# A change to a kernel

A Trainium2 kernel in raw Bass. Each change is traced through the code before it is run; then its result is given, and at the end why.

## The inputs

From the reference program:

~~~python
kernel_name = 'mk_conv_preact_d2_conv_nchw256_r4_45886f'
~~~

The reference program's inputs, by name, type and shape:

~~~text
x: float32 [8, 64, 16, 16]
L0_conv_W_qkv: float32 [256, 64]
L0_conv_b_qkv: float32 [256]
L0_conv_W1: float32 [32, 64]
L0_conv_b1: float32 [32]
L0_conv_W2: float32 [64, 32]
L0_conv_b2: float32 [64]
L0_conv_Wp: float32 [64, 64]
L0_conv_bp: float32 [64]
L1_conv_w_om: float32 [108, 64, 3, 3]
L1_conv_b_om: float32 [108]
L1_conv_w_dcn: float32 [64, 64, 3, 3]
~~~

## The kernel

This version passes the check below. Parts that the changes do not touch are left out, as marked.

~~~python
import concourse.bass as bass
from concourse import mybir
from contextlib import ExitStack
B, C, H, W = 8, 64, 16, 16
HW = H * W
HALVES = 2
J = B // HALVES
P = HALVES * C
N = J * HW
ALL = B * HW
TAPS = 9
PH, PW = H + 2, W + 2
HEADS, HD = 8, 8
SCALE = float(HD) ** -0.5
EPS = 1e-5
GC = 2
DG = 4
CG = C // DG
PAIRS = (TAPS + 1) // 2
OM = 3 * DG * TAPS
ND = DG * TAPS
STACK = 3 * ND
STRIP = 2
# ... lines 24 to 26 left out
ROWS = STRIP + 2 * REACH
QUARTERS = ROWS // 2
SHIFTS = 7
CENTER = SHIFTS // 2
FIRST_ROW = -(1 + REACH) - ROWS * CENTER
SROWS = H + 2 * (1 + REACH)
TROWS = ROWS * (SHIFTS - 1) + SROWS
BANK = 512
HF = HW // 2
CHUNKS = 3
TC = TAPS // CHUNKS
CONV = [0, 1, 2, 3]
TAPSTEPS = 6
POOL_TAPS = 3
STEPS = TAPS
T = B * STEPS
WIDE = QUARTERS * HW
RING = 12
UNITS = T // 2
HX = 6
LEAD = 3
SIDE = STRIPS // 2
SP = STRIP * W
DX = DG * W
# ... lines 51 to 56 left out
MSLOT = 3 * BANK + 3 * HW
# ... lines 58 to 61 left out
PAIRS_AT = {(0, 1): (5, 4), (0, 2): (6, 4), (0, 3): (7, 4), (0, 4): (8, 4),
# ... lines 63 to 73 left out
def seventh(i, m):
    at = i * STEPS + m - 1
# ... lines 76 to 84 left out
def bass_local_attention_then_deformable_conv(nc, x, cf, wom, sel16, rows16, out):
    fp32, bf16, fp16 = mybir.dt.float32, mybir.dt.bfloat16, mybir.dt.float16
# ... lines 87 to 89 left out
    AX = mybir.AxisListType
    KEPT = [("gnp", P), ("gnd", P), ("ident", P), ("wfin", PAIRS * C), ("fold", C), ("bias", 8), ("table", 5)]
    ATTENTION = [("wqkv", 4 * P), ("w1", P), ("w2", P), ("wp", P), ("headsum", 2 * 32)]
    with ExitStack() as ctx:
        def sb(name, shape, dt=fp32):
            return ctx.enter_context(nc.sbuf_tensor(name, shape, dt))
        def sem(name):
            return ctx.enter_context(nc.semaphore(name))
        def views(words, *names):
            out_, at = {}, 0
# ... lines 100 to 102 left out
            assert at <= words.shape[1], (at, words.shape)
            return out_
        kept = sb("kept", [P, sum(n for _, n in KEPT)])
        cst = views(kept, *KEPT)
        gnp, gnd, ident, bias = (cst[k] for k in ("gnp", "gnd", "ident", "bias"))
        bcast = sb("bcast", [P, (2 * DG + 2 * J) * P], fp16)
        by_rows = sb("by_rows", [P, 2 * QUARTERS * P], fp16)
        selx = sb("selx", [STACK + 2, TAPS * P], bf16)
        own = sb("own_group", [P, DG])
        shiftbias = sb("shiftbias", [P, SHIFTS])
        sely = sb("s_sely", [STACK + 2, PAIRS * P], bf16)
        selm = sb("s_selm", [STACK + 2, 3 * P + 3 * C], bf16)
        wa = sb("wa", [P, 3 * C])
# ... lines 116 to 121 stand in the diff
        pair = sb("pair", [P, 4 * J])
        gap2 = sb("gap2", [P, J])
        vareps = sb("vareps", [P, J])
        rstd = sb("rstd", [P, J])
        PAD = J * PH * PW
        vals = sb("vals_attw", [P, 3 * 6 * C])
        cst.update(views(vals, *ATTENTION))
        attw = vals[:, 0:sum(n for _, n in ATTENTION)]
        conv_words = sb("conv_staged", [P, TAPSTEPS * OM + 2 * PAD])
        v = views(conv_words, ("womt", TAPSTEPS * OM), ("dup0", PAD), ("dup1", PAD))
        womt, dup = v["womt"], [v["dup0"], v["dup1"]]
        x_words = sb("x_parts", [P, 2 * N + P + 3 * BANK + BANK])
# ... lines 134 to 140 left out
        prod = smp[:, 0:TAPS * N]
        ATT = [("pooled", N), ("q", N), ("chans", N), ("hidden", N), ("img", PAD), ("kpad", PAD), ("hsum", J * PH * W),
               ("gate", N), ("att", N), ("vpad", PAD), ("dlog", TAPS * HF), ("lmax", HF), ("den", HF)]
        window_words = sb("windows_attention", [P, max(len(PAIRROWS) * P + 2 * MSLOT, sum(n for _, n in ATT))])
        v = views(window_words, *ATT)
        pooled, q, chans, hidden, img, kpad, hsum, gate, att, vpad, dlog, lmax, den = (v[k] for k, _ in ATT)
        v = views(window_words, ("xs", len(PAIRROWS) * P), ("masks", 2 * MSLOT))
        xs, masks = v["xs"], v["masks"]
        INSIDE = (SROWS - 2 * STRIP) * DX
        homes = [smp[:, 0:INSIDE], smp[:, STEPS * WIDE - WIDE:][:, 0:INSIDE], xs[:, len(INNER) * P:][:, 0:INSIDE],
                 x_words[:, N:N + INSIDE]]
# ... lines 152 to 158 stand in the diff
        amax = sb("amax", [OM, len(CONV) + 1])
        far = sb("far", [1, 2])
        choice = sb("choice", [1, 1], i32)
        ybias = sb("ybias", [P, 1])
        x2seq = sb("x2seq", [C, ALL])
        ps = ctx.enter_context(nc.psum_tensor("ps", [P, 8 * BANK], fp32))
        def bank(i, n=1):
            return ps[:, i * BANK:(i + n) * BANK]
        def images(t, w=HW):
            return t[:, :].rearrange("p (j n) -> p j n", j=J)
        def padded(t):
            return t[:, :].rearrange("p (j r c) -> p j r c", j=J, r=PH)
        def shifted(t, tap):
            return padded(t)[:, :, tap // 3:tap // 3 + H, tap % 3:tap % 3 + W]
        def halfimages(ap, c):
            return grid(ap)[:, 2 * c:2 * c + 2]
        def grid(ap):
            return ap.rearrange("p (j r c) -> p j r c", j=J, r=H)
        def group_mask(rows):
            return own[:, :].unsqueeze(1).unsqueeze(3).to_broadcast([P, rows, DG, W])
        def staged_image(j):
            return staged[:, j * SROWS * DX:(j + 1) * SROWS * DX].rearrange("p (r d x) -> p r d x", r=SROWS, d=DG)
        def by_matrix(a, quarter):
            at = a * QUARTERS + quarter
            return by_rows[:, at * P:(at + 1) * P]
# ... lines 184 to 189 stand in the diff
            at = c % 2 * MSLOT
            if k < 3:
                return masks[:, at + k * BANK:at + (k + 1) * BANK]
            return masks[:, at + 3 * BANK + (k - 3) * HW:at + 3 * BANK + (k - 2) * HW]
        def mask_of(i, part):
            c, side_ = divmod(i, 2)
            at = c % 2 * MSLOT
            if part < 2:
                m = masks[:, at:at + 3 * BANK].rearrange("p (k i n) -> p k i n", k=3, i=2)[:, :, side_, part * HF:(part + 1) * HF]
            else:
                m = masks[:, at + 3 * BANK:at + MSLOT].rearrange("p (k i n) -> p k i n", k=3, i=2)[:, :, side_]
            return m.rearrange("p k (s n) -> p s k n", n=SP)
        s_x = [sem("s_x0"), sem("s_x1")]
        s_cst, s_wom, s_sel, s_rows = sem("s_cst"), sem("s_wom"), sem("s_sel"), sem("s_rows")
        s_zero = sem("s_zero")
        s_bn = sem("s_bn")
# ... lines 206 to 215 stand in the diff
        s_x2, s_x2seq = sem("s_x2"), sem("s_x2seq")
        s_tall, s_dup0, s_dup1 = sem("s_tall"), sem("s_dup0"), sem("s_dup1")
        s_conv, s_omraw, s_om, s_parts = (sem(n) for n in ("s_conv", "s_omraw", "s_om", "s_parts"))
        s_stack = {k: [sem(f"s_{k}stack{n}") for n in range(len(CONV))] for k in "xym"}
        s_amaxed = sem("s_amaxed")
        s_amax, s_amaxT, s_choice = sem("s_amax"), sem("s_amaxT"), sem("s_choice")
        s_byrows = sem("s_byrows")
        s_staged, s_ybias, s_shiftbias = sem("s_staged"), sem("s_ybias"), sem("s_shiftbias")
        s_tr, s_xsa, s_xsd = sem("s_tr"), sem("s_xsa"), sem("s_xsd")
        s_mb, s_mask = sem("s_mb"), sem("s_mask")
        s_sely, s_absy, s_hiy, s_uy, s_loy = (sem(n) for n in ("s_sely", "s_absy", "s_hiy", "s_uy", "s_loy"))
        s_selx, s_absx, s_hatx = (sem(n) for n in ("s_selx", "s_absx", "s_hatx"))
        s_by, s_mult, s_chunk, s_vals, s_fin, s_acc = (sem(n) for n in (
            "s_by", "s_mult", "s_chunk", "s_vals", "s_fin", "s_acc"))
        s_settled = sem("s_settled")
        s_half, s_y, s_out = sem("s_half"), sem("s_y"), sem("s_out")
        PER = {s_selx: UNITS, s_absx: UNITS, s_hatx: UNITS, s_by: T, s_mult: T, s_chunk: CHUNK * B, s_vals: VALS * B, s_fin: B,
               s_acc: B, s_half: B, s_sely: 3 * B, s_absy: 3 * B, s_hiy: 3 * B, s_uy: 2 * 3 * B, s_loy: 3 * B,
               s_mb: SLICES * len(CONV), s_mask: SLICES * len(CONV), s_tr: groups(None), s_xsa: (groups(None) + 1) // 2,
               s_xsd: groups(None) // 2}
        FEWER = {s_tr: 4, s_xsa: 2, s_xsd: 2}
        def reach(eng, signal, n, it):
            if not isinstance(it, int):
                eng.wait_ge(signal, it * PER[signal] - FEWER.get(signal, 0) + n)
            elif n > 0:
                eng.wait_ge(signal, n)
# ... lines 242 to 251 stand in the diff
            for c in range(2):
                sp.dma_start(xin[:, c * BANK:(c + 1) * BANK], x[:, c * BANK:(c + 1) * BANK]).then_inc(s_x[c], 16)
            sp.dma_start(bcast[:, 2 * DG * P:], sel16["bcast"][:, 3 * DG * P:]).then_inc(s_bcast, 16)
            sp.dma_start(womt[:, :], wom).then_inc(s_wom, 16)
            sp.dma_start(selx[:, :].bitcast(u16), sel16["selx"]).then_inc(s_selxd, 16)
            sp.dma_start(bcast[:, 0:2 * DG * P], sel16["bcast"][:, DG * P:3 * DG * P]).then_inc(s_byd, 16)
            sp.dma_start(sely[:, :].bitcast(u16), sel16["sely"]).then_inc(s_sel, 16)
            for k in range(3):
                for a in range(2):
                    sp.dma_start(selm[:, k * P + a * C:k * P + (a + 1) * C].bitcast(u16).rearrange("p (d c) -> p d c", d=DG),
                                 mask_columns(sel16["selm"], 3 * a + k)).then_inc(s_sel, 16)
                sp.dma_start(selm[:, 3 * P + k * C:3 * P + (k + 1) * C].bitcast(u16).rearrange("p (d c) -> p d c", d=DG),
# ... lines 264 to 277 left out
            for i in range(B):
                sp.wait_ge(s_y, i + 1)
                sp.dma_start(in_order(out, i), result[:, i * HW:(i + 1) * HW]).then_inc(s_out, 16)
# ... lines 281 to 283 left out
            with sp.If(passes > 1):
                for i in range(B):
                    sp.wait_ge(s_y, B + i + 1)
                    sp.dma_start(in_order(out, i), result[:, i * HW:(i + 1) * HW]).then_inc(s_out, 16)
                sp.wait_ge(s_out, 2 * 16 * B)
        @block.gpsimd
        def _(pool):
            nc.gpsimd.memset(img[:, :], 0.0).then_inc(s_zero, 1)
            nc.gpsimd.memset(hsum[:, :], 0.0).then_inc(s_zero, 1)
            nc.gpsimd.memset(minushalf[:, :], -0.5).then_inc(s_zero, 1)
            nc.gpsimd.memset(kpad[:, :], 0.0).then_inc(s_zero, 1)
            nc.gpsimd.memset(vpad[:, :], 0.0).then_inc(s_zero, 1)
            nc.gpsimd.memset(wb[:, :], 0.0).then_inc(s_wzero, 1)
            nc.gpsimd.memset(dup[0], 0.0).then_inc(s_zero, 1)
            nc.gpsimd.memset(dup[1], 0.0).then_inc(s_zero, 1)
# ... lines 299 to 311 stand in the diff
                dst = by_rows[:, a * QUARTERS * P:(a + 1) * QUARTERS * P].rearrange("p (r d x) -> p r d x", r=ROWS, d=DG)
                nc.gpsimd.tensor_copy(dst, src).then_inc(s_byrows, 1)
            pool.wait_ge(s_ev, 8)
            for t in range(2):
                pool.wait_ge(s_pbcopy, t + 1)
                nc.gpsimd.tensor_tensor(grid(prod[:, t * N:(t + 1) * N]), grid(prod[:, t * N:(t + 1) * N]),
# ... lines 318 to 324 stand in the diff
            nc.gpsimd.tensor_tensor(rstd[:, :], vareps[:, :], minushalf[:, :], ALU.pow).then_inc(s_rstd, 1)
            def stage(j, shift):
                rows = images(tall)[:, j, bass.ds(shift * (ROWS * W), SROWS * W)].rearrange("p (r x) -> p r x", r=SROWS)
                nc.gpsimd.tensor_tensor(staged_image(j), rows.unsqueeze(2).to_broadcast([P, SROWS, DG, W]), group_mask(SROWS),
                                        ALU.mult).then_inc(s_staged, 1)
            def low_y(i, e, it):
                k, w = 3 * i + e, YW[e]
                d = disty[C:P, k % 2 * BANK:k % 2 * BANK + w]
                hi = haty[i % 2][C:P, e * BANK:e * BANK + w]
# ... lines 334 to 338 left out
                nc.gpsimd.tensor_scalar(d, d, -1.0, 1.0, ALU.add, ALU.mult).then_inc(s_uy, 1)
                reach(pool, s_uy, 2 * k + 2, it)
                nc.gpsimd.tensor_tensor(hi, d, hi, ALU.add).then_inc(s_loy, 1)
# ... lines 342 to 357 left out
                    sampling(it)
        @block.scalar
        def _(act):
            act.dma_start(kept[:, :], cf[:, 0:kept.shape[1]]).then_inc(s_kept, 16)
            act.dma_start(attw, cf[:, kept.shape[1]:]).then_inc(s_cst, 16)
            act.wait_ge(s_kept, 16)
            act.wait_ge(s_zero, 5)
            nc.scalar.copy(by_tap[:, :].rearrange("p (a d c) -> p a d c", a=2, d=DG),
                           ident.rearrange("p (d a c) -> p a d c", a=2, d=DG)).then_inc(s_perm, 1)
# ... lines 367 to 374 stand in the diff
            nc.scalar.copy(wa3[lower, 1], swapped[lower, 0]).then_inc(s_wfin, 1)
            nc.scalar.copy(wa3[upper, 0:3:2], straight[upper, 1:3]).then_inc(s_wfin, 1)
            nc.scalar.copy(wa3[upper, 1], swapped[upper, 2]).then_inc(s_wfin, 1)
            nc.scalar.copy(wb3[lower, 0:3:2, 0], straight[lower, 3:5]).then_inc(s_wfin, 1)
# ... lines 379 to 416 stand in the diff
            nc.scalar.copy(shifted(dup[1], 4)[0:C], source).then_inc(s_dup1, 1)
            nc.scalar.copy(shifted(dup[1], 3)[C:P], source).then_inc(s_dup1, 1)
            def offsets(n):
                act.wait_ge(s_conv, n + 1)
                if n >= 2:
                    act.wait_ge(s_amaxed, n - 1)
                o = om[:, n % 2 * BANK:(n % 2 + 1) * BANK]
                nc.scalar.activation(o, bank(4 + n % 2 * 2)[0:OM], ACT.Identity, bias=bias[0:OM, 7:8]).then_inc(s_omraw, 1)
                act.wait_ge(s_omraw, n + 1)
                nc.scalar.activation(o[0:ND], o[0:ND], ACT.Tanh, scale=0.5).then_inc(s_om, 1)
            def window_out(g, it, src):
                reach(act, s_tr, g + 1, it)
                nc.scalar.copy(xs[:, g * BANK:(g + 1) * BANK], bank(src)).then_inc(s_xsa, 1)
            def mask_out(c, k, it):
# ... lines 431 to 433 left out
                nc.scalar.copy(mask_slice(c, k), bank(7)[:, 0:BANK if k < 3 else HW]).then_inc(s_mask, 1)
            def distance_y(i, e, it):
# ... lines 436 to 439 left out
                if isinstance(it, int):
                    nc.scalar.activation(d, bank(7)[:, 0:w], ACT.Abs).then_inc(s_absy, 1)
                else:
                    nc.scalar.activation(d, bank(7)[:, 0:w], ACT.Abs, bias=ybias[:, :]).then_inc(s_absy, 1)
                reach(act, s_absy, k + 1, it)
                reach(act, s_by, STEPS * (i - 1), it)
                nc.scalar.activation(haty[i % 2][:, e * BANK:e * BANK + w], d, ACT.Relu, bias=1.0,
                                     scale=-1.0).then_inc(s_hiy, 1)
            def hat_x(v, it):
# ... lines 449 to 451 left out
                nc.scalar.activation(h, bank(5), ACT.Abs).then_inc(s_absx, 1)
                reach(act, s_absx, v + 1, it)
                nc.scalar.activation(h, h, ACT.Relu, bias=1.0, scale=-1.0).then_inc(s_hatx, 1)
# ... lines 455 to 472 left out
            for i in range(3):
                act.dma_start(stack["x"][i * ND:(i + 1) * ND, 0:BANK], parts[2 * ND:3 * ND, 0, i]).then_inc(s_stack["x"][0], 16)
# ... lines 475 to 496 left out
        def _(dve):
            chain = [0]
            def link(ins):
                chain[0] += 1
                ins.then_inc(s_dve, 1)
                dve.wait_ge(s_dve, chain[0])
            def norm_stats(src, j):
                for i in (j, j + 1):
                    nc.vector.bn_stats(halfstat[:, 6 * i:6 * i + 6], src[:, i * HW:(i + 1) * HW]).then_inc(s_bn, 1)
# ... lines 506 to 509 left out
            def norm(src, n):
# ... lines 511 to 515 left out
                nc.vector.scalar_tensor_tensor(vareps[:, :], gap2[:, :], EPS, var, ALU.add, ALU.add).then_inc(s_eps, 1)
# ... lines 517 to 524 left out
            dve.wait_ge(s_zero, 2)
            norm(xin, 1)
            for j in range(J):
                ins = normalise(shifted(img, 4)[:, j], xin, j)
            link(ins)
            for c in range(2):
                im = padded(img)[:, 2 * c:2 * c + 2]
                hs = hsum[:, :].rearrange("p (j r c) -> p j r c", j=J, r=PH)[:, 2 * c:2 * c + 2]
                mid = hs[:, :, 1:H + 1, :]
                po = halfimages(pooled[:, :], c)
                link(nc.vector.tensor_tensor(mid, im[:, :, 1:H + 1, 0:W], im[:, :, 1:H + 1, 1:W + 1], ALU.add))
                link(nc.vector.tensor_tensor(mid, mid, im[:, :, 1:H + 1, 2:W + 2], ALU.add))
                link(nc.vector.tensor_tensor(po, hs[:, :, 0:H, :], hs[:, :, 1:H + 1, :], ALU.add))
                nc.vector.tensor_tensor(po, po, hs[:, :, 2:H + 2, :], ALU.add).then_inc(s_pool, 1)
            dve.wait_ge(s_kept, 16)
            nc.vector.tensor_reduce(own[:, :], ident.rearrange("p (h d c) -> p d h c", h=HALVES, d=DG), AX.XY,
                                    ALU.add).then_inc(s_own, 1)
# ... lines 542 to 552 stand in the diff
            d3 = dlog[:, :].rearrange("p (t n) -> p t n", t=TAPS)
            link(nc.vector.tensor_reduce(lmax[:, :], logits.rearrange("p t n -> p n t"), AX.X, ALU.max))
            for k in range(CHUNKS):
# ... lines 556 to 587 stand in the diff
                nc.vector.tensor_tensor(att[:, cols], bank(2 + c), gate[:, cols], ALU.mult).then_inc(s_attn, 1)
            for c in range(2):
                cols = slice(c * BANK, (c + 1) * BANK)
                dve.wait_ge(s_proj, c + 1)
                nc.vector.scalar_tensor_tensor(x2[:, cols], bank(c), bias[:, 6:7], xin[:, cols], ALU.add,
                                               ALU.add).then_inc(s_x2, 1)
            for c in range(2):
# ... lines 595 to 607 stand in the diff
            def stage(j):
                dve.wait_ge(s_tall, j + 1)
                rows = images(tall)[:, j, (ROWS * CENTER + STRIP) * W:(ROWS * CENTER + SROWS - STRIP) * W]
                rows = rows.rearrange("p (r x) -> p r x", x=W).unsqueeze(2).to_broadcast([P, SROWS - 2 * STRIP, DG, W])
                nc.vector.tensor_tensor(homes[j].rearrange("p (r d x) -> p r d x", d=DG, x=W), rows,
                                        group_mask(SROWS - 2 * STRIP), ALU.mult).then_inc(s_staged, 1)
            dve.wait_ge(s_own, 1)
            for j in range(2):
                stage(j)
            dve.wait_ge(s_x2seq, 16 * HALVES)
            dve.wait_ge(s_dup0, 2)
            def offset_part(n, step):
# ... lines 620 to 631 left out
                elif step == 3:
                    nc.vector.tensor_tensor(part[2], rest, part[1], ALU.subtract).then_inc(s_parts, 1)
# ... lines 634 to 636 left out
            def window_out(g, it, src):
                reach(dve, s_tr, g + 1, it)
                nc.vector.tensor_copy(xs[:, g * BANK:(g + 1) * BANK], bank(src)).then_inc(s_xsd, 1)
            def multiply(t, it):
# ... lines 641 to 649 left out
                rows = bank(t % 2 * 2, 2)[:, 0:WIDE].rearrange("p (q n) -> p q n", n=HW)
                cols = hx[:, t // 2 % HX * BANK + t % 2 * HW:][:, 0:HW]
                nc.vector.tensor_tensor(pairs, rows, cols.unsqueeze(1).to_broadcast([P, QUARTERS, HW]),
                                        ALU.mult).then_inc(s_mult, 1)
            def values(i, part, it):
# ... lines 655 to 661 left out
                sums = bank(6 if part == 1 else 4)[:, 0:w].rearrange("p (s k n) -> p s k n", k=3, n=SP)
                dst = vals[:, part * w:(part + 1) * w].rearrange("p (s k n) -> p s k n", k=3, n=SP)
                nc.vector.tensor_tensor(dst, sums, mask_of(i, part), ALU.mult).then_inc(s_vals, 1)
            def accumulate(i, it):
# ... lines 666 to 671 left out
                else:
                    nc.vector.tensor_tensor(a, lower, a, ALU.add).then_inc(s_half, 1)
                    reach(dve, s_half, i + 1, it)
                nc.vector.tensor_tensor(a, upper, a, ALU.add).then_inc(s_acc, 1)
            def finish(i, n):
                if n == 1:
                    dve.wait_ge(s_acc, i + 1)
                nc.vector.scalar_tensor_tensor(result[:, i * HW:(i + 1) * HW], acc[:, i * HW:(i + 1) * HW], 0.0,
                                               in_order(x2seq, i), ALU.max, ALU.add).then_inc(s_y, 1)
            def farthest():
# ... lines 682 to 685 left out
                nc.vector.tensor_scalar(choice[0:1, 0:1], far[0:1, 1:2], 1.0, None, ALU.add).then_inc(s_choice, 1)
# ... lines 687 to 743 left out
        def _(pe):
            def pair_stats(n):
                pe.wait_ge(s_stats, n * J)
                nc.tensor.matmul(bank(7)[:, 0:2 * J], gnp, meanvar[:, :], start=True, stop=True)
                nc.tensor.matmul(bank(7)[:, 2 * J:4 * J], gnd, meanvar[:, :], start=True, stop=True).then_inc(s_pair, 1)
            def dense(dst, w, src, c, signal):
                nc.tensor.matmul(bank(dst + c), w, src[:, c * BANK:(c + 1) * BANK], start=True, stop=True).then_inc(signal, 1)
            def keep_warm(products):
                for _ in range(products):
                    nc.tensor.matmul(bank(3), ident, kept[:, 0:BANK], start=True, stop=True)
# ... lines 754 to 770 stand in the diff
                else:
                    pe.wait_ge(s_prodpool, n)
                for part in range(2):
                    for j in (2 * c, 2 * c + 1):
                        ins = nc.tensor.matmul(ps[32 * j:32 * j + 32, t * HF:(t + 1) * HF],
                                               cst["headsum"][:, 32 * part:32 * part + 32],
                                               prod[:, t * N + j * HW + part * HF:][:, 0:HF], start=(part == 0),
                                               stop=(part == 1), skip_group_check=True)
                ins.then_inc(s_log, 1)
            mine = TAPS - POOL_TAPS
            for c in range(2):
                for k in range(POOL_TAPS):
# ... lines 783 to 800 stand in the diff
                    ins = nc.tensor.matmul(bank(2 + c), ident, prod[:, t * N + c * BANK:][:, 0:BANK],
# ... lines 802 to 824 stand in the diff
                dense(0, cst["wp"], att, c, s_proj)
            keep_warm(2)
            pair_stats(2)
            keep_warm(4)
            def convolve(n, k):
                h, j = n // 2, n % 2 * 2
                ky, single = divmod(k, 2)
                if k == 0:
                    if h == 0:
                        pe.wait_ge(s_dup0, n + 1)
# ... lines 835 to 838 left out
                ins = nc.tensor.matmul(bank(4 + n % 2 * 2)[0:OM], womt[:, k * OM:(k + 1) * OM],
                                       shifted(dup[h], 3 * ky + 2 * single)[:, j:j + 2], start=(k == 0),
                                       stop=(k == TAPSTEPS - 1))
                if k == TAPSTEPS - 1:
                    ins.then_inc(s_conv, 1)
            def windows(g, it, dst):
                settled(pe, it)
                for k in range(4):
                    j, odd, m = PAIRROWS[4 * g + k]
                    if isinstance(it, int):
                        at = (STRIP * (m - 1) + odd) * DX
                        rows = homes[j][:, at:at + STRIP * DX]
                    else:
                        at = (j * SROWS + STRIP * m + odd) * DX
                        rows = staged[:, at:at + STRIP * DX]
                    ins = nc.tensor.transpose(bank(dst)[:, k * P:(k + 1) * P], rows, ident)
                ins.then_inc(s_tr, 1)
# ... lines 856 to 860 left out
            def spread_mask(c, k, it):
# ... lines 862 to 864 left out
                if k < 3:
                    nc.tensor.matmul(bank(7), selm[:, k * P:(k + 1) * P], src, start=True, stop=True).then_inc(s_mb, 1)
                    return
                w = selm[:, 3 * P + (k - 3) * C:3 * P + (k - 2) * C]
                for half in range(2):
                    ins = nc.tensor.matmul(bank(7)[half * C:(half + 1) * C, 0:HW], w,
                                           src.rearrange("p (i h n) -> p h i n", i=2, h=2)[:, half], start=True, stop=True)
                ins.then_inc(s_mb, 1)
            def select_y(i, e, it):
                if isinstance(it, int) and e == 0 and i % 2 == 0:
                    pe.wait_ge(s_stack["y"][i // 2], 16 * 3)
                for k in range(YW[e] // HW):
                    p = 2 * e + k
                    ins = nc.tensor.matmul(bank(7)[:, k * HW:(k + 1) * HW], sely[:, p * P:(p + 1) * P],
                                           stack["y"][:, i * HW:(i + 1) * HW], start=True, stop=True)
                ins.then_inc(s_sely, 1)
            def select_x(v, it):
# ... lines 882 to 884 left out
                for k in range(2):
                    i, tap = divmod(2 * v + k, STEPS)
                    ins = nc.tensor.matmul(bank(5)[:, k * HW:(k + 1) * HW], selx[:, tap * P:(tap + 1) * P],
                                           stack["x"][:, i * HW:(i + 1) * HW], start=True, stop=True)
                ins.then_inc(s_selx, 1)
            def spread_y(t, it):
# ... lines 891 to 895 left out
                for k in range(QUARTERS):
                    at = t % 2 * 2 * BANK + k * HW
                    ins = nc.tensor.matmul(ps[:, at:at + HW], by_matrix(a, QUARTERS - 1 - k),
                                           haty[i % 2][:, p * HW:(p + 1) * HW], start=True, stop=True)
                ins.then_inc(s_by, 1)
# ... lines 901 to 910 left out
            def product(i, ki, m, side, dst, start, stop):
                first, strips = strips_with(m, side)
                rows, inner = pair_of_rows(i, ki, m)
                at = (first - side * SIDE) * 3 * SP
# ... lines 915 to 919 left out
            def products(i, tiles, dst, part, it):
                lists = [needed(i, ki, side, it) for ki, side in tiles]
                for m in range(part * 3, part * 3 + 3):
                    for n, (ki, side) in enumerate(tiles):
                        at = side * SIDE + m
                        if at in lists[n]:
                            ins = product(i, ki, at, side, dst[n * C:(n + 1) * C], at == lists[n][0], at == lists[n][-1])
                if part:
                    ins.then_inc(s_chunk, 1)
# ... lines 929 to 940 left out
            def final(i, it):
# ... lines 942 to 948 left out
                def below(h, kj, top, stop=False):
                    at = (2 * kj + top) * C
# ... lines 951 to 964 left out
            def sampling(it):
                for t in range(T):
# ... lines 967 to 992 left out
                    if (i, m) in PAIRS_AT and isinstance(it, int):
                        g, dst = PAIRS_AT[i, m]
# ... lines 995 to 1040 left out
            pe.wait_ge(s_wfin, 8)
# ... lines 1042 to 1061 left out
def _layout(a):
# ... lines 1063 to 1068 left out
    def rows(v):
# ... lines 1070 to 1075 left out
    spread = np.zeros((J, 2, HALVES * HEADS, J, 2, P))
# ... lines 1077 to 1082 left out
    wfin = np.zeros((DG, 2, CG, PAIRS, C), np.float32)
# ... lines 1084 to 1091 left out
    bias = np.stack([rows(bq[:, t]) for t in range(4)] + [
# ... lines 1093 to 1153 left out
~~~

## The check

Each version is built for the chip and then run in the instruction-level simulator with its race detector on. The run must end, and the outputs must be finite and agree with the reference within bounds. A version can fail by a data race, a semaphore race, a deadlock, NaN or inf, wrong values, a read of memory that it has not written, or a refusal by the build. The simulator fills memory that was never written with NaN and refuses most reads of bytes that still belong to an earlier tile.

## Change 1, to the kernel above

~~~diff
--- before.py
+++ after.py
@@ -116,6 +116,8 @@
         wb = sb("wb", [P, 6 * C])
         by_tap = sb("by_tap", [P, P])
         b2half = sb("b2half", [P, 1])
+        threehalf = sb("threehalf", [P, 1])
+        cross = sb("cross", [P, C], fp16)
         minushalf = sb("minushalf", [P, J])
         halfstat = sb("halfstat", [P, 6 * J])
         meanvar = sb("meanvar", [P, 2 * J])
@@ -152,7 +154,7 @@
         hx = sb("hx_selx", [P, HX * BANK])
         haty2 = sb("haty", [P, 2 * PAIRS * HW], fp16)
         haty = [haty2[:, k * PAIRS * HW:(k + 1) * PAIRS * HW] for k in range(2)]
-        phi, plo = haty2[:, 0:TAPS * HF], haty2[:, TAPS * HF:2 * TAPS * HF]
+        halves = [haty2[:, k * PAIRS * HW:(k + 1) * PAIRS * HW] for k in range(2)]
         disty = sb("disty", [P, 2 * BANK])
         tall = sb("tall", [P, J * TROWS * W])
         stack = {k: sb(f"stack_{k}", [STACK + 2, ALL], bf16) for k in "xym"}
@@ -184,6 +186,8 @@
         def in_order(t, i):
             h, j = divmod(i, J)
             return t[:, (j * HALVES + h) * HW:(j * HALVES + h + 1) * HW]
+        def parts_at(c):
+            return [slice(0, C), slice(C, P)][::1 - 2 * c]
         def mask_columns(t, tap):
             return t[:, tap // 2 * P:(tap // 2 + 1) * P].rearrange("p (d e c) -> p e d c", d=DG, e=2)[:, tap % 2]
         def mask_slice(c, k):
@@ -206,10 +210,11 @@
         s_kept, s_bcast, s_byd, s_selxd, s_own = sem("s_kept"), sem("s_bcast"), sem("s_byd"), sem("s_selxd"), sem("s_own")
         s_perm, s_wtap, s_wzero, s_wfin = sem("s_perm"), sem("s_wtap"), sem("s_wzero"), sem("s_wfin")
         s_stats, s_pair, s_eps, s_rstd = sem("s_stats"), sem("s_pair"), sem("s_eps"), sem("s_rstd")
-        s_pool, s_qkv, s_ev, s_chans = sem("s_pool"), sem("s_qkv"), sem("s_ev"), sem("s_chans")
-        s_up, s_hid, s_down, s_gate = sem("s_up"), sem("s_hid"), sem("s_down"), sem("s_gate")
-        s_prod, s_prodpool, s_log, s_dlog, s_exp, s_prob, s_hi, s_lo = (sem(n) for n in (
-            "s_prod", "s_prodpool", "s_log", "s_dlog", "s_exp", "s_prob", "s_hi", "s_lo"))
+        s_pool, s_qkv, s_qps, s_ev, s_chans = (sem(n) for n in ("s_pool", "s_qkv", "s_qps", "s_ev", "s_chans"))
+        s_up, s_hid, s_down, s_tanh, s_gate = (sem(n) for n in ("s_up", "s_hid", "s_down", "s_tanh", "s_gate"))
+        s_prod, s_prodpool, s_log, s_dlog, s_exp, s_hi, s_lo = (sem(n) for n in (
+            "s_prod", "s_prodpool", "s_log", "s_dlog", "s_exp", "s_hi", "s_lo"))
+        s_stacked, s_den, s_recip, s_rhi, s_rlo = (sem(n) for n in ("s_stacked", "s_den", "s_recip", "s_rhi", "s_rlo"))
         s_pb, s_pv, s_pbcopy, s_pvpool, s_pvsum, s_att, s_attn, s_proj = (sem(n) for n in (
             "s_pb", "s_pv", "s_pbcopy", "s_pvpool", "s_pvsum", "s_att", "s_attn", "s_proj"))
         s_dve = sem("s_dve")
@@ -242,10 +247,13 @@
         def settled(eng, it):
             if not isinstance(it, int):
                 eng.sem_inc(s_settled, 1)
-        QKV = [(0, 0), (1, 0), (0, 1), (1, 1), (3, 0), (3, 1), (2, 0), (2, 1)]
-        QK = 4
-        BORDER = [2, 0, 3, 1] + list(range(4, TAPS))
-        PB = [4, 6, 0]
+        QKV = [(0, 0), (1, 0), (3, 0), (0, 1), (1, 1), (2, 0), (3, 1), (2, 1)]
+        QKV_BANK = [6, 4, 3, 7, 5, 4, 6, 5]
+        Q_OUT, K_OUT, CHANS_OUT = [1, 3], [2, 4], [5, 7]
+        RECIP = TAPS
+        BORDER = [2, 0, 3, 1, 4, 5, 6, 7, RECIP, 8]
+        PB = [4, 0, 6]
+        PV = {t: n + 1 for n, t in enumerate(t for t in BORDER if t > 1)}
         block = ctx.enter_context(nc.Block())
         @block.sync
         def _(sp):
@@ -299,13 +307,17 @@
             pool.wait_ge(s_zero, 7)
             pool.wait_ge(s_eps, 1)
             nc.gpsimd.tensor_tensor(rstd[:, :], vareps[:, :], minushalf[:, :], ALU.pow).then_inc(s_rstd, 1)
-            pool.wait_ge(s_pool, 2)
-            nc.gpsimd.memset(tall[:, :], 0.0).then_inc(s_zero, 1)
-            for c in range(2):
-                pool.wait_ge(s_ev, 2 + 2 * c)
+            pool.wait_ge(s_kept, 16)
+            nc.gpsimd.tensor_tensor(cross[:, :], ident[:, 0:C], ident[:, C:P], ALU.add).then_inc(s_stacked, 1)
+            pool.wait_ge(s_bcast, 16)
+            nc.gpsimd.tensor_tensor(bcast[:, 2 * DG * P:(2 * DG + J) * P], bcast[:, 2 * DG * P:(2 * DG + J) * P],
+                                    bcast[:, (2 * DG + J) * P:], ALU.add).then_inc(s_stacked, 1)
+            for c in range(2):
+                pool.wait_ge(s_ev, Q_OUT[c])
                 for t in range(TAPS - POOL_TAPS, TAPS):
                     nc.gpsimd.tensor_tensor(halfimages(prod[:, t * N:(t + 1) * N], c), halfimages(q[:, :], c),
                                             shifted(kpad, t)[:, 2 * c:2 * c + 2], ALU.mult).then_inc(s_prodpool, 1)
+            nc.gpsimd.memset(tall[:, :], 0.0).then_inc(s_zero, 1)
             pool.wait_ge(s_byd, 16)
             for a in range(2):
                 src = bcast[:, 0:2 * DG * P].rearrange("p (d a r x) -> p a r d x", d=DG, a=2, r=WROWS)[:, a, 0:ROWS]
@@ -318,7 +330,7 @@
                                         shifted(vpad, t), ALU.mult).then_inc(s_pvpool, 1)
             pool.wait_ge(s_pvpool, 2)
             nc.gpsimd.tensor_tensor(prod[:, 0:N], prod[:, 0:N], prod[:, N:2 * N], ALU.add).then_inc(s_pvpool, 1)
-            pool.wait_ge(s_pv, 6)
+            pool.wait_ge(s_pv, PV[7])
             nc.gpsimd.tensor_tensor(prod[:, 6 * N:7 * N], prod[:, 6 * N:7 * N], prod[:, 7 * N:8 * N],
                                     ALU.add).then_inc(s_pvpool, 1)
             pool.wait_ge(s_eps, 2)
@@ -367,8 +379,8 @@
             act.wait_ge(s_wtap, 1)
             act.wait_ge(s_wzero, 1)
             lower, upper = slice(0, C), slice(C, P)
-            straight = bank(5)[:, 0:PAIRS * C].rearrange("p (k o) -> p k o", o=C)
-            swapped = bank(6)[:, 0:PAIRS * C].rearrange("p (k o) -> p k o", o=C)
+            straight = bank(1)[:, 0:PAIRS * C].rearrange("p (k o) -> p k o", o=C)
+            swapped = bank(2)[:, 0:PAIRS * C].rearrange("p (k o) -> p k o", o=C)
             wa3 = wa[:, :].rearrange("p (k o) -> p k o", o=C)
             wb3 = wb[:, :].rearrange("p (k h o) -> p k h o", k=3, h=2)
             nc.scalar.copy(wa3[lower, 0:3:2], straight[lower, 0:2]).then_inc(s_wfin, 1)
@@ -379,38 +391,57 @@
             nc.scalar.copy(wb3[lower, 1, 0], swapped[lower, 3]).then_inc(s_wfin, 1)
             nc.scalar.copy(wb3[upper, 0:3:2, 1], swapped[upper, 3:5]).then_inc(s_wfin, 1)
             nc.scalar.copy(wb3[upper, 1, 1], straight[upper, 3]).then_inc(s_wfin, 1)
+            def out_of_q(c):
+                act.wait_ge(s_qkv, 3 * c + 1)
+                nc.scalar.activation(bank(6 + c), bank(6 + c), ACT.Identity, bias=bias[:, 0:1],
+                                     scale=1.0 / TAPS).then_inc(s_qps, 1)
+                act.wait_ge(s_qps, c + 1)
+                nc.scalar.copy(q[:, c * BANK:(c + 1) * BANK], bank(6 + c)).then_inc(s_ev, 1)
+                out_of_qkv(3 * c + 1)
             def out_of_qkv(n):
                 t, c = QKV[n]
-                dst = {0: halfimages(q[:, :], c), 1: shifted(kpad, 4)[:, 2 * c:2 * c + 2],
-                       2: shifted(vpad, 4)[:, 2 * c:2 * c + 2], 3: halfimages(chans[:, :], c)}[t]
+                dst = {1: shifted(kpad, 4)[:, 2 * c:2 * c + 2], 2: shifted(vpad, 4)[:, 2 * c:2 * c + 2],
+                       3: halfimages(chans[:, :], c)}[t]
                 act.wait_ge(s_qkv, n + 1)
-                nc.scalar.activation(dst, bank(2 * t + c).rearrange("p (j r c) -> p j r c", j=2, r=H), ACT.Identity,
+                nc.scalar.activation(dst, bank(QKV_BANK[n]).rearrange("p (j r c) -> p j r c", j=2, r=H), ACT.Identity,
                                      bias=bias[:, t:t + 1], scale=1.0 / TAPS).then_inc(s_ev, 1)
-            for n in range(QK + 2):
+            for c in range(2):
+                out_of_q(c)
+            for n in (2, 5, 6):
                 out_of_qkv(n)
             for k in range(CHUNKS):
                 act.wait_ge(s_dlog, k + 1)
-                e = dlog[:, k * TC * HF:(k + 1) * TC * HF]
-                nc.scalar.activation(e, e, ACT.Exp, scale=SCALE).then_inc(s_exp, 1)
-            for n in range(QK + 2, len(QKV)):
-                out_of_qkv(n)
+                cols = slice(k * TC * HF, (k + 1) * TC * HF)
+                nc.scalar.activation(dlog[:, cols], dlog[:, cols], ACT.Exp, scale=SCALE).then_inc(s_exp, 1)
+                act.wait_ge(s_exp, k + 1)
+                for c in range(2):
+                    high, _ = parts_at(c)
+                    nc.scalar.copy(halves[c][high, cols], dlog[high, cols]).then_inc(s_hi, 1)
+                if k == 0:
+                    out_of_qkv(7)
             for c in range(2):
                 act.wait_ge(s_up, c + 1)
-                nc.scalar.activation(hidden[:, c * BANK:(c + 1) * BANK], bank(6 + c), ACT.Relu,
+                nc.scalar.activation(hidden[:, c * BANK:(c + 1) * BANK], bank(3 - c), ACT.Relu,
                                      bias=bias[:, 4:5]).then_inc(s_hid, 1)
-            act.wait_ge(s_chans, 1)
-            for c in range(2):
-                act.wait_ge(s_down, c + 1)
-                nc.scalar.activation(gate[:, c * BANK:(c + 1) * BANK], bank(6 + c), ACT.Tanh, bias=b2half[:, :],
-                                     scale=0.5).then_inc(s_gate, 1)
-            for k in range(CHUNKS):
-                act.wait_ge(s_prob, k + 1)
-                cols = slice(k * TC * HF, (k + 1) * TC * HF)
-                nc.scalar.copy(phi[:, cols], dlog[:, cols]).then_inc(s_hi, 1)
-            for n in range(2):
+            def spread_out(n):
                 pos = BORDER.index(n)
                 act.wait_ge(s_pb, pos + 1)
                 nc.scalar.copy(prod[:, n * N:(n + 1) * N], bank(PB[pos % 3], 2)).then_inc(s_pbcopy, 1)
+            spread_out(0)
+            act.wait_ge(s_chans, 2)
+            for c in range(2):
+                act.wait_ge(s_down, c + 1)
+                nc.scalar.activation(gate[:, c * BANK:(c + 1) * BANK], bank(3 - c), ACT.Tanh, bias=b2half[:, :],
+                                     scale=0.5).then_inc(s_tanh, 1)
+            spread_out(1)
+            for c in range(2):
+                act.wait_ge(s_tanh, c + 1)
+                nc.scalar.activation(gate[:, c * BANK:(c + 1) * BANK], gate[:, c * BANK:(c + 1) * BANK], ACT.Identity,
+                                     bias=threehalf[:, :], scale=0.5).then_inc(s_gate, 1)
+            act.wait_ge(s_recip, 1)
+            for c in range(2):
+                high, _ = parts_at(c)
+                nc.scalar.copy(halves[c][high, TAPS * HF:], den[high]).then_inc(s_rhi, 1)
             act.wait_ge(s_tall, J)
             act.wait_ge(s_zero, 7)
             source = images(tall)[C:P, :, -FIRST_ROW * W:(-FIRST_ROW + H) * W].rearrange("p j (r c) -> p j r c", r=H)
@@ -542,11 +573,13 @@
             for n in range(1, SHIFTS):
                 shift = n - 1 + n // (CENTER + 1)
                 nc.vector.memset(shiftbias[:, n:n + 1], -float(ROWS * (shift - CENTER))).then_inc(s_shiftbias, 1)
+            nc.vector.memset(threehalf[:, :], 1.5).then_inc(s_chans, 1)
             nc.vector.tensor_scalar(b2half[:, :], bias[:, 5:6], 0.5, None, ALU.mult).then_inc(s_chans, 1)
             for c in range(2):
-                dve.wait_ge(s_ev, 2 + 2 * c)
+                dve.wait_ge(s_ev, K_OUT[c])
                 for t in range(TAPS - POOL_TAPS):
-                    nc.vector.tensor_tensor(halfimages(prod[:, t * N:(t + 1) * N], c), halfimages(q[:, :], c),
+                    nc.vector.tensor_tensor(halfimages(prod[:, t * N:(t + 1) * N], c),
+                                            bank(6 + c).rearrange("p (j r c) -> p j r c", j=2, r=H),
                                             shifted(kpad, t)[:, 2 * c:2 * c + 2], ALU.mult).then_inc(s_prod, 1)
             dve.wait_ge(s_log, 2 * TAPS)
             logits = ps[:, 0:TAPS * HF].rearrange("p (t n) -> p t n", t=TAPS)
@@ -556,32 +589,46 @@
                 taps = slice(k * TC, (k + 1) * TC)
                 nc.vector.tensor_tensor(d3[:, taps], logits[:, taps], lmax[:, :].unsqueeze(1).to_broadcast([P, TC, HF]),
                                         ALU.subtract).then_inc(s_dlog, 1)
-            dve.wait_ge(s_exp, CHUNKS)
-            link(nc.vector.tensor_reduce(den[:, :], d3.rearrange("p t n -> p n t"), AX.X, ALU.add))
-            link(nc.vector.reciprocal(den[:, :], den[:, :]))
             for k in range(CHUNKS):
-                taps = slice(k * TC, (k + 1) * TC)
-                nc.vector.tensor_tensor(d3[:, taps], d3[:, taps], den[:, :].unsqueeze(1).to_broadcast([P, TC, HF]),
-                                        ALU.mult).then_inc(s_prob, 1)
-            for k in range(CHUNKS):
-                dve.wait_ge(s_hi, k + 1)
+                dve.wait_ge(s_exp, k + 1)
                 cols = slice(k * TC * HF, (k + 1) * TC * HF)
-                dve.wait_ge(s_prob, k + 1)
-                nc.vector.tensor_tensor(plo[:, cols], dlog[:, cols], phi[:, cols], ALU.subtract).then_inc(s_lo, 1)
-            dve.wait_ge(s_ev, 8)
-            def pv_sum(a, b, n):
-                dve.wait_ge(s_pv, n)
-                nc.vector.tensor_tensor(prod[:, a * N:(a + 1) * N], prod[:, a * N:(a + 1) * N],
-                                        prod[:, b * N:(b + 1) * N], ALU.add).then_inc(s_pvsum, 1)
-            for t in range(2, TAPS):
+                for c in range(2):
+                    high, low_ = parts_at(c)
+                    dve.wait_ge(s_hi, 2 * k + c + 1)
+                    nc.vector.tensor_tensor(halves[c][low_, cols], dlog[high, cols], halves[c][high, cols],
+                                            ALU.subtract).then_inc(s_lo, 1)
+            dve.wait_ge(s_ev, len(QKV))
+            def pv_product(t):
                 pos = BORDER.index(t)
                 dve.wait_ge(s_pb, pos + 1)
                 nc.vector.tensor_tensor(grid(prod[:, t * N:(t + 1) * N]), grid(bank(PB[pos % 3], 2)),
                                         shifted(vpad, t), ALU.mult).then_inc(s_pv, 1)
-                if t in (3, 5):
-                    pv_sum(t - 1, t, t - 1)
+            def pv_sum(a, b):
+                dve.wait_ge(s_pv, PV[b])
+                nc.vector.tensor_tensor(prod[:, a * N:(a + 1) * N], prod[:, a * N:(a + 1) * N],
+                                        prod[:, b * N:(b + 1) * N], ALU.add).then_inc(s_pvsum, 1)
+            pv_product(2)
+            pv_product(3)
+            pv_sum(2, 3)
+            pv_product(4)
+            pv_product(5)
+            dve.wait_ge(s_den, 1)
+            nc.vector.reciprocal(den[:, :], bank(2)[:, 0:HF]).then_inc(s_recip, 1)
+            pv_sum(4, 5)
+            dve.wait_ge(s_recip, 1)
+            for c in range(2):
+                high, low_ = parts_at(c)
+                dve.wait_ge(s_rhi, c + 1)
+                nc.vector.tensor_tensor(halves[c][low_, TAPS * HF:], den[high], halves[c][high, TAPS * HF:],
+                                        ALU.subtract).then_inc(s_rlo, 1)
+            pv_product(6)
+            pv_product(7)
+            pos = BORDER.index(RECIP)
+            dve.wait_ge(s_pb, pos + 1)
             dve.wait_ge(s_gate, 2)
-            link(nc.vector.tensor_scalar(gate[:, :], gate[:, :], 0.5, 1.5, ALU.mult, ALU.add))
+            nc.vector.tensor_tensor(gate[:, :], bank(PB[pos % 3], 2), gate[:, :], ALU.mult).then_inc(s_pv, 1)
+            pv_product(8)
+            dve.wait_ge(s_pv, PV[RECIP])
             for c in range(2):
                 dve.wait_ge(s_att, c + 1)
                 cols = slice(c * BANK, (c + 1) * BANK)
@@ -595,13 +642,13 @@
                 dve.wait_ge(s_x2, c + 1)
                 norm_stats(x2, 2 * c)
             norm(x2, 2)
-            dve.wait_ge(s_zero, 8)
             low = slice(0, C)
             for part in range(2):
                 for j in (2 * part, 2 * part + 1):
                     normalise(shifted(dup[0], 4)[low, j], x2, j, low)
                     ins = normalise(shifted(dup[0], 3)[C:P, j], x2, j, low)
                 ins.then_inc(s_dup0, 1)
+            dve.wait_ge(s_zero, 8)
             for j in range(J):
                 normalise(tall[:, :].rearrange("p (j r c) -> p j r c", j=J, r=TROWS)[
                     :, j, -FIRST_ROW:-FIRST_ROW + H, :], x2, j).then_inc(s_tall, 1)
@@ -754,17 +801,19 @@
             pe.wait_ge(s_kept, 16)
             pair_stats(1)
             pe.wait_ge(s_perm, 1)
-            nc.tensor.matmul(bank(5)[:, 0:PAIRS * C], by_tap[:, :], cst["wfin"], start=True, stop=True)
-            nc.tensor.matmul(bank(6)[0:C, 0:PAIRS * C], by_tap[:, C:P], cst["wfin"], start=True, stop=True)
-            nc.tensor.matmul(bank(6)[C:P, 0:PAIRS * C], by_tap[:, 0:C], cst["wfin"], start=True, stop=True).then_inc(s_wtap, 1)
+            nc.tensor.matmul(bank(1)[:, 0:PAIRS * C], by_tap[:, :], cst["wfin"], start=True, stop=True)
+            nc.tensor.matmul(bank(2)[0:C, 0:PAIRS * C], by_tap[:, C:P], cst["wfin"], start=True, stop=True)
+            nc.tensor.matmul(bank(2)[C:P, 0:PAIRS * C], by_tap[:, 0:C], cst["wfin"], start=True, stop=True).then_inc(s_wtap, 1)
             keep_warm(2)
             pe.wait_ge(s_cst, 16)
-            def qkv(t, c):
+            def qkv(n):
+                t, c = QKV[n]
                 pe.wait_ge(s_pool, c + 1)
-                dense(2 * t, cst["wqkv"][:, t * P:(t + 1) * P], pooled, c, s_qkv)
-            for t, c in QKV[:QK]:
-                qkv(t, c)
-            pe.wait_ge(s_ev, QK)
+                nc.tensor.matmul(bank(QKV_BANK[n]), cst["wqkv"][:, t * P:(t + 1) * P], pooled[:, c * BANK:(c + 1) * BANK],
+                                 start=True, stop=True).then_inc(s_qkv, 1)
+            for n in range(5):
+                qkv(n)
+            pe.wait_ge(s_wfin, 8)
             def logits(t, c, n):
                 if t < TAPS - POOL_TAPS:
                     pe.wait_ge(s_prod, n)
@@ -783,18 +832,20 @@
                     logits(2 * k, c, c * mine + 2 * k + 1)
                     logits(2 * k + 1, c, c * mine + 2 * k + 2)
                     logits(mine + k, c, c * POOL_TAPS + k + 1)
-            for t, c in QKV[QK:]:
-                qkv(t, c)
-            for c in range(2):
-                pe.wait_ge(s_ev, QK + 1 + c)
-                dense(6, cst["w1"], chans, c, s_up)
-            for c in range(2):
-                pe.wait_ge(s_hid, c + 1)
-                dense(6, cst["w2"], hidden, c, s_down)
-            keep_warm(2)
+            pe.wait_ge(s_ev, K_OUT[1])
+            qkv(5)
+            pe.wait_ge(s_prod, 2 * mine)
+            pe.wait_ge(s_ev, Q_OUT[1])
+            qkv(6)
+            qkv(7)
+            for c in range(2):
+                pe.wait_ge(s_ev, CHANS_OUT[c])
+                if c:
+                    pe.wait_ge(s_dlog, CHUNKS)
+                nc.tensor.matmul(bank(3 - c), cst["w1"], chans[:, c * BANK:(c + 1) * BANK], start=True,
+                                 stop=True).then_inc(s_up, 1)
             pe.wait_ge(s_ev, len(QKV))
-            pe.wait_ge(s_gate, 2)
-            pe.wait_ge(s_bcast, 16)
+            pe.wait_ge(s_stacked, 2)
             def pv_total(t, signal, count):
                 pe.wait_ge(signal, count)
                 for c in range(2):
@@ -802,23 +853,48 @@
                                            start=(t == 2), stop=(t == 6))
                     if t == 6:
                         ins.then_inc(s_att, 1)
-            for pos, t in enumerate(BORDER):
-                pe.wait_ge(s_lo, t // TC + 1)
+            def spread(t):
+                pos = BORDER.index(t)
+                if t == RECIP:
+                    pe.wait_ge(s_rlo, 2)
+                else:
+                    pe.wait_ge(s_lo, 2 * (t // TC + 1))
                 if pos >= 3:
                     before = BORDER[pos - 3]
                     if before < 2:
                         pe.wait_ge(s_pbcopy, before + 1)
                     else:
-                        pe.wait_ge(s_pv, before - 1)
+                        pe.wait_ge(s_pv, PV[before])
                 for i in range(2 * J):
-                    c = (2 * DG + i) * P
-                    for prob in (phi, plo):
-                        ins = nc.tensor.matmul(ps[:, PB[pos % 3] * BANK + i * HF:][:, 0:HF], bcast[:, c:c + P],
-                                               prob[:, t * HF:(t + 1) * HF], start=(prob is phi), stop=(prob is plo))
+                    at = (2 * DG + i % J) * P
+                    ins = nc.tensor.matmul(ps[:, PB[pos % 3] * BANK + i * HF:][:, 0:HF], bcast[:, at:at + P],
+                                           halves[i // J][:, t * HF:(t + 1) * HF], start=True, stop=True)
                 ins.then_inc(s_pb, 1)
-                if pos == 6:
-                    pv_total(2, s_pvsum, 1)
-            for sums in ((4, s_pvsum, 2), (0, s_pvpool, 3), (8, s_pv, 7), (6, s_pvpool, 4)):
+            spread(2)
+            spread(0)
+            spread(3)
+            for c in range(2):
+                pe.wait_ge(s_hid, c + 1)
+                nc.tensor.matmul(bank(3 - c), cst["w2"], hidden[:, c * BANK:(c + 1) * BANK], start=True,
+                                 stop=True).then_inc(s_down, 1)
+            spread(1)
+            spread(4)
+            spread(5)
+            pe.wait_ge(s_tanh, 2)
+            for c in range(2):
+                rows = slice(c * C, (c + 1) * C)
+                for t in range(TAPS):
+                    ins = nc.tensor.matmul(bank(2)[rows, 0:HF], cross[:, :], halves[c][:, t * HF:(t + 1) * HF], start=(t == 0),
+                                           stop=(t == TAPS - 1))
+            ins.then_inc(s_den, 1)
+            spread(6)
+            spread(7)
+            pe.wait_ge(s_recip, 1)
+            pv_total(2, s_pvsum, 1)
+            spread(RECIP)
+            pv_total(4, s_pvsum, 2)
+            spread(8)
+            for sums in ((0, s_pvpool, 3), (8, s_pv, PV[8]), (6, s_pvpool, 4)):
                 pv_total(*sums)
             for c in range(2):
                 pe.wait_ge(s_attn, c + 1)
~~~

### Trace

1. The hunks in order.
 - `threehalf` [128,1] and `cross` [128,64] fp16 are new in SBUF.
 - `phi`/`plo` become `halves[0..1]`, 1280 fp16 columns each inside `haty2`.
 - `parts_at(c)` gives (lower, upper) for c=0 and (upper, lower) for c=1.
 - Semaphores: `s_qps`, `s_tanh`, `s_stacked`, `s_den`, `s_recip`, `s_rhi`, `s_rlo` are added; `s_prob` goes.
 - The tables `QKV`, `QKV_BANK`, `Q_OUT`, `K_OUT`, `CHANS_OUT`, `BORDER`, `PB`, `PV` are new or changed.
 - Pool: builds `cross`, folds `bcast`, waits `Q_OUT[c]` before its tap products, memsets `tall` later, and waits `PV[7]`.
 - ACT: weight copies read banks 1 and 2; `out_of_q`, split exp/hi copies, hidden, tanh, gate and reciprocal hi copies.
 - DVE: products read q from banks 6 and 7; lo halves, reciprocal, gate product, and a later `s_zero` wait.
 - PE: new bank map, `spread`, the den matmuls and the new order.

2. Fold arithmetic. HF=128, TAPS*HF=1152, PAIRS*HW=1280, so slot RECIP=9 is columns 1152:1280 and fits. `halves[0]` holds hi of rows 0:64 on partitions 0:64 and lo on 64:128; `halves[1]` is the mirror. Block i of `bcast` selects rows 16i..16i+15, by `spread` of shape (J, 2, 16, J, 2, P), and Pool adds block i+4 into block i. For i=0 the matmul on `halves[0]` adds hi at rows 0:16 and lo at 64:80. For i=7, block 3 with `halves[1]` takes rows 112:128 (hi) and 48:64 (lo). The value is hi+lo in both cases.

3. Denominator. `cross` has ones at p%64==m, so `bank(2)[0:64]` sums `halves[0]` over nine taps and `bank(2)[64:128]` sums `halves[1]`. The two groups start in different quadrants, and the Trainium skill's page "PSUM — Partial Sum Buffer" says a first matmul clears bits only in the quadrants it writes. Neither group disturbs the other.

4. QKV banks. n=0..4 write banks 6, 4, 3, 7, 5. Is bank 7 free of pair statistics? `qkv` waits `s_pool`, incremented by DVE after `norm`, so yes. Is bank 2 free of weight copies when logits (banks 0 to 2) begin? PE executes `pe.wait_ge(s_wfin, 8)`, and ACT makes eight such copies. qkv(5) reuses bank 4 after `s_ev`>=4, past the K evacuation at 2. qkv(6) reuses bank 6 after `s_prod`>=12 and `s_ev`>=3; qkv(7) reuses bank 5 past count 4. These close.

5. The `s_ev` numbering. ACT runs `out_of_q(0)`: `activation(bank(6), bank(6)...)` increments `s_qps`, then `nc.scalar.copy(q[:, 0:512], bank(6)).then_inc(s_ev, 1)` makes `s_ev`=1. Then `out_of_qkv(1)`, with QKV[1]=(1,0), writes `shifted(kpad, 4)[:, 0:2]` and makes `s_ev`=2. For c=1, q makes 3, and `out_of_qkv(4)`, writing kpad images 2:4, makes 4. Then n=2, 5, 6 make 5, 6, 7, and n=7 makes 8. `CHANS_OUT`=[5,7] matches chans halves 0 and 1. `K_OUT`=[2,4] matches the kpad halves, and `Q_OUT`=[1,3] the q copies.

6. DVE products. `dve.wait_ge(s_ev, K_OUT[c])` gives 2 and 4. They read bank 6+c, rewritten and copied out by counts 1 and 3, and kpad, written by counts 2 and 4. Both operands are ordered.

7. Pool products. `pool.wait_ge(s_ev, Q_OUT[c])` is followed by `tensor_tensor(prod..., halfimages(q[:, :], c), shifted(kpad, t)[:, 2 * c:2 * c + 2], ALU.mult)` for t=6, 7, 8. For c=0 the wait is `s_ev`>=1, which covers q[:, 0:512]. Who writes kpad images 0:2? The ACT instruction whose increment makes `s_ev` 2. Is that write otherwise ordered before Pool's read? Pool's earlier waits are `s_zero` 7, `s_eps` 1, `s_kept` 16 and `s_bcast` 16; none follows the K evacuation. `s_ev`>=1 can be met while ACT still waits for `s_qkv`>=2 or is writing kpad. Tap 6 reads padded rows 2:18, columns 0:16; the write covers rows 1:17, columns 1:17. They overlap.

8. Could the second trip be safe? For c=1 the wait is 3, which covers q half 1 and kpad half 0, but kpad images 2:4 belong to count 4. The same gap repeats. The removed lines waited `2 + 2 * c`, that is 2 and 4, under an order in which both q and K of a half preceded that count. The new values fall one evacuation short. The reverse order does not exist either: ACT's kpad write waits only on `s_qkv`, never on Pool's products. The Trainium skill's overview says engines run in parallel and synchronise only through semaphores, so nothing closes this.

9. Remaining places.
 - `spread(0)` writes banks 0 and 1 after `s_dlog`>=3, awaited before the second up matmul. Banks 4/5 and 6/7 come after `s_ev`>=8 and `s_prod`>=12.
 - `PV` comes out as 2:1, 3:2, 4:3, 5:4, 6:5, 7:6, 9:7, 8:8, matching the DVE issue order.
 - den writes bank 2 after `s_tanh`>=2, and `pv_total(2)` writes banks 2 and 3 after `s_recip`.
 - The dup0 write without `s_zero` 8: the second `rstd` comes from Pool after its `s_zero` 7 wait, assuming `norm`'s omitted lines wait `s_rstd`.
 - Deadlock: ACT's spread_out(0) needs spread(0), which PE issues before the down matmuls; ACT's tanh needs those, and PE issues spread(1) next. No cycle appears in the printed lines.

10. Weighing. The arithmetic, bank reuse and counts hold. The Pool reads of kpad have no order against ACT's writes on either half, on any schedule, and this comes early, before the softmax. Even if stale zeros could shift values, the detector should report the unordered access to kpad in SBUF first. The forecast is a data race.

Verdict before the run: it fails with a data race (chance of passing: 4 in 100).

### Result

The version failed with a data race.

~~~text
RaceCondition: Single-core race (core 0)
READ(windows_attention) without proper synchronization with prior op WRITE(windows_attention) which is Activation instruction #14, but this READ is only synchronized with Activation instructions through #13.
Prior Instruction I-761 : ACT Activation wait:S[s_qkv]>=2 out=[dt.float32@windows_attention_set+5411:[[15360, 128], [324, 2], [18, 16], [1, 16]]] in=[dt.float32@ps_set+2048:[[4096, 128], [1, 512]], dt.float32@kept_set+769:[[781, 128], [1, 1]], 0.1111111111111111, 0] func=ActivationFunctionType.Identity  update:S[s_ev]++1
Current Instruction I-176 :  PL TensorTensor wait:S[s_ev]>=1 out=[dt.float32@smp_prod_set+6144:[[9216, 128], [1, 512]]] in=[dt.float32@windows_attention_set+1024:[[15360, 128], [1, 512]], dt.float32@windows_attention_set+5428:[[15360, 128], [324, 2], [18, 16], [1, 16]]] op=AluOpType.mult  update:S[s_prodpool]++1
~~~

## Trying a fix

Steps 7 and 8 found this fault. I-761 is `out_of_qkv(1)`, Activation #14, writing kpad images 0:2; I-176 is Pool's tap 6 product at `s_ev`>=1, ordered only through #13. Pool needs `K_OUT[c]`, 2 and 4, which also cover both q copies.

~~~diff
--- before.py
+++ after.py
@@ -314,5 +314,5 @@
                                     bcast[:, (2 * DG + J) * P:], ALU.add).then_inc(s_stacked, 1)
             for c in range(2):
-                pool.wait_ge(s_ev, Q_OUT[c])
+                pool.wait_ge(s_ev, K_OUT[c])
                 for t in range(TAPS - POOL_TAPS, TAPS):
                     nc.gpsimd.tensor_tensor(halfimages(prod[:, t * N:(t + 1) * N], c), halfimages(q[:, :], c),
~~~

Counts 2 and 4 come from the kpad evacuations, and ACT copies each q half before them, so both Pool operands are ordered. PE issues `qkv(0)` to `qkv(4)` before any Pool product is needed, so the larger counts bring no deadlock. The other printed waits, banks and `PV` counts close on a retrace. What remains is a fault hidden behind this early one, in a left-out line or in the values of the folded softmax. Chance of passing: 87 in 100.

The patched version passed the check.

The pass confirms that waits of 2 and 4 order Pool's kpad reads on both halves, and that no further fault shows in the simulator; the patched version was not run on a chip. The patch cures the fault and adds no order beyond what the operands need. It gives up only Pool's start between the q copy and the K write, which was the race itself.

## Why change 1 failed

A wait must reach the increment of the last write that its reader uses, whichever operand that write fills, unless something else already orders that write before the reader. The rule comes from the code and the message. Before the change, `2 + 2 * c` stood behind both q and K of the half. A chip could be harmed too: the Trainium skill's overview says that engines synchronise only through semaphores, so Pool could multiply by the memset zeros or half-written keys.

The trace in hindsight. The forecast was right. Step 7 decided it, built on the `s_ev` numbering in step 5; step 8 holds as well, and the patched version mends both halves with one line. Recounted: `CHANS_OUT` 5 and 7, eight weight copies, `s_prod` 12 and the `PV` order hold.

Step 2's row map rests on left-out `spread` lines without saying so. Step 4's claim that bank 7 is free rests partly on the omitted body of `norm`, and step 9 openly assumes that `norm` waits on `s_rstd`. The patched version keeps all of these, so in the simulator they cause no failure.

To carry over. When evacuations are reordered and a wait is renamed to one operand's count, check that the count, or another order such as an earlier wait, also covers the last write of every other operand the waiting instruction reads.
